# A change to a kernel

A Trainium2 kernel in raw Bass. Each change is traced through the code before it is run; then its result is given, and at the end why.

## The inputs

The reference program's inputs, by name, type and shape:

~~~text
x: float32 [128, 64, 128]
ctx_1024: float32 [128, 64, 128]
mask_BxS2_ik0: int32 [128, 64]
mask_BxSxS2_bf1: bool [128, 64, 64]
L0_xattn_Wq: float32 [128, 128]
L0_xattn_bq: float32 [128]
L0_xattn_Wk: float32 [128, 128]
L0_xattn_bk: float32 [128]
L0_xattn_Wv: float32 [128, 128]
L0_xattn_bv: float32 [128]
L0_xattn_Wo: float32 [128, 128]
L0_xattn_bo: float32 [128]
L0_ffn_Wr: float32 [128, 16]
L0_ffn_br: float32 [16]
L0_ffn_W1: float32 [16, 128, 256]
L0_ffn_b1: float32 [16, 256]
L0_ffn_W2: float32 [16, 256, 128]
L0_ffn_b2: float32 [16, 128]
L1_xattn_Wq: float32 [128, 128]
L1_xattn_Wkv: float32 [128, 256]
L1_xattn_Wo: float32 [128, 128]
L1_ffn_up: float32 [8, 256, 128]
L1_ffn_gate: float32 [8, 256, 128]
L1_ffn_down: float32 [8, 128, 256]
L1_ffn_router: float32 [8, 128]
L1_ffn_w_up_s: float32 [256, 128]
L1_ffn_w_gate_s: float32 [256, 128]
L1_ffn_w_down_s: float32 [128, 256]
~~~

## The kernel

This version passes the check below. Parts that the changes do not touch are left out, as marked.

~~~python
from contextlib import ExitStack
import concourse.bass as bass
from concourse import mybir
F32 = mybir.dt.float32
BF16 = mybir.dt.bfloat16
I32 = mybir.dt.int32
U32 = mybir.dt.uint32
U8 = mybir.dt.uint8
ALU = mybir.AluOpType
ACT = mybir.ActivationFunctionType
AX = mybir.AxisListType
P = 128
B, S, C = 128, 64, 128
TILES = B * S // P
GROUPS = TILES // 2
GT = 2 * P
# ... lines 17 to 21 left out
STRIPS = 4
# ... lines 23 to 27 left out
LEAD = 2
FINAL_ROW = 2 * C + 16
X_CHUNKS = 4
def needed(count):
    return not isinstance(count, int) or count > 0
def settle(eng, passed):
    eng.sem_inc(passed, 1)
def within(t, n):
    return not isinstance(t, int) or 0 <= t < n
def rounds(eng, body, n, first=1, last=1, start=0):
# ... lines 38 to 43 left out
def opening(nc, A, R):
    n = TILES // X_CHUNKS
    with ExitStack() as ctx:
        sem = lambda name: R.semaphore(nc, "op_" + name)
# ... lines 48 to 56 left out
        first = [(R.w0[n][:, :], A["a0_" + n]) for n in ("wk", "wq", "wv", "wo")]
# ... lines 58 to 64 left out
        def _(sp):
            for c in range(X_CHUNKS):
                tiles = slice(c * n, (c + 1) * n)
                if c == 1:
                    sp.wait_ge(w_loaded, 16 * len(first))
                sp.dma_start(R.x[:, tiles, :], R.xd[:, tiles, :]).then_inc(R.x_loaded[c], 16)
            for place, data in later:
                sp.dma_start(place, data).then_inc(R.later_loaded, 16)
        @block.scalar
        def _(act):
            for place, data in first:
                act.dma_start(place, data).then_inc(w_loaded, 16)
# ... lines 77 to 113 left out
        def _(dve):
# ... lines 115 to 119 left out
            dve.wait_ge(w_loaded, 16 * len(first))
# ... lines 121 to 133 left out
class Deviations:
    def __init__(self, nc, ctx, R, tag, first, last):
        sem = lambda name: R.semaphore(nc, f"{tag}_{name}")
        self.R, self.tiles = R, slice(first, last)
        self.half = ctx.enter_context(nc.sbuf_tensor(tag + "_half", [P, last - first], F32))
        self.link, self.var_done, self.sd_done, self.ready = sem("link"), sem("var_done"), sem("sd_done"), sem("rstd_ready")
    def first_half(self, dve):
# ... lines 141 to 145 left out
        dve.tensor_tensor(R.rstd[:, t], m2(0), m2(1), ALU.add).then_inc(link, 1)
# ... lines 147 to 149 left out
        dve.tensor_scalar(R.rstd[:, t], R.rstd[:, t], 1.0 / C, None, ALU.mult).then_inc(link, 1)
        dve.wait_ge(link, 6)
        dve.scalar_tensor_tensor(R.rstd[:, t], half[:, :], 0.25, R.rstd[:, t], ALU.mult, ALU.add).then_inc(self.var_done, 1)
    def second_half(self, dve):
        R, t = self.R, self.tiles
        dve.wait_ge(self.sd_done, 1)
        dve.reciprocal(R.rstd[:, t], R.rstd[:, t]).then_inc(self.ready, 1)
        dve.wait_ge(self.ready, 1)
    def on_scalar(self, act):
        t = self.tiles
        act.wait_ge(self.var_done, 1)
        act.activation(self.R.rstd[:, t], self.R.rstd[:, t], ACT.Sqrt, bias=self.R.eps[:, 0:1]).then_inc(self.sd_done, 1)
def layer0_attention(nc, A, R, N):
    NT, NG, E = TILES, GROUPS, N.experts
    CHUNKS = [8] * 6 + [4] * 4
    FIRST = [sum(CHUNKS[:c]) for c in range(len(CHUNKS) + 1)]
    LATE = 3
    CHOOSES = {FIRST[c + 1] // 2 - 1 + LATE: c for c in range(len(CHUNKS))}
    RANKED = [i + 2 if i < NG else i + 1 for i in CHOOSES]
    PLACES = [i + 1 if i <= NG else i for i in RANKED]
    LAST = NG + LATE
# ... lines 171 to 179 stand in the diff
        sem = lambda name: R.semaphore(nc, "a0_" + name)
        x_sb, ident, w = R.x, R.ident, R.w0
        ctxT = sb("ctxT", [P, 2, GT])
        xn, xnT = sb("xn", [P, 2, C]), sb("xnT", [P, GT])
        qx, kx = sb("qx", [P, 2, GT]), sb("kx", [P, 2, PER, GT])
# ... lines 185 to 188 left out
        ao, aoT = sb("ao", [P, 2, H0, D0]), sb("aoT", [P, GT])
        K = Ranks(nc, ctx, A, R, N, max(CHUNKS))
        DEV = Deviations(nc, ctx, R, "n0b", TILES // X_CHUNKS, TILES)
# ... lines 192 to 198 stand in the diff
        ps_o = ps("ps_o", [P, 512])
        o_cols = ps_o[:, 0:2 * H0 * (D0 + 1)].rearrange("p (u h c) -> p u h c", u=2, c=D0 + 1)
        l_ps = ps_o[:, 2 * H0 * (D0 + 1):2 * H0 * (D0 + 1) + 2 * E]
        y_ps = ps_o[:, 0:GT].rearrange("p (u c) -> p u c", u=2)
        first_rank = 2 * H0 * (D0 + 1) + 2 * E
        rank_ps = ps_o[:, first_rank:first_rank + (max(CHUNKS) + 1) * E].rearrange("p (t e) -> p t e", e=E)
        v_ps = ps_p[:, GT:2 * GT].rearrange("p (b j d) -> p b j d", b=4, d=D0)
        loaded = [sem(f"loaded{g}") for g in range(2)]
        passed, ones_made, earlier_made, zeros_made = sem("passed"), sem("ones_made"), sem("earlier_made"), sem("zeros_made")
        st0_done, slots_done, table_ready = sem("st0_done"), sem("slots_done"), sem("table_ready")
        xn_ready, xb_done, xk_done, xnT_ready, kx_ready = (sem(n) for n in ("xn_ready", "xb_done", "xk_done", "xnT_ready", "kx_ready"))
        qv_done, qv_ready = sem("qv_done"), sem("qv_ready")
        s_done, mx_done, d_ready, p_ready = sem("s_done"), sem("mx_done"), sem("d_ready"), sem("p_ready")
        t_done, t_evac, o_done = sem("t_done"), sem("t_evac"), sem("o_done")
# ... lines 213 to 219 stand in the diff
            def load(G, g):
                if needed(G - 1):
                    sp.wait_ge(qv_done, G - 1)
                sp.dma_start(ctxT[:, g, :], A["ctxT"][:, bass.ds(GT * G, GT)]).then_inc(loaded[g], 16)
            def body(i):
                for g in range(2):
                    load(2 * i + g, g)
# ... lines 227 to 232 left out
        def _(pool):
            def bias(G):
                pool.wait_ge(xn_ready, 2 * G + 2)
                settle(pool, passed)
                pool.tensor_tensor(x_sb[:, bass.ds(2 * G, 2), :], x_sb[:, bass.ds(2 * G, 2), :], R.bo[:, :, :], ALU.add).then_inc(xb_done, 1)
            def inverse(D):
                pool.wait_ge(ag_done, D + 1)
                settle(pool, passed)
                pool.tensor_scalar(var[:, :], mv[:, :, 1], EPS, None, ALU.add).then_inc(var_ready, 1)
# ... lines 242 to 247 stand in the diff
            for h in range(2):
                pool.memset(R.vx1[h * S:(h + 1) * S, :, :, P + h], 1.0).then_inc(ones_made, 1)
            pool.wait_ge(ones_made, 4)
# ... lines 251 to 259 left out
            def body(p, k, low):
                i = 2 * p + k
                if within(i + 2, NG):
# ... lines 263 to 268 stand in the diff
                tiles = min(MOST, max(placed, default=0) - sent)
                for t in range(sent, sent + tiles):
                    K.send(pool, max(c for c in range(len(CHUNKS)) if FIRST[c] <= t), t, t + 1)
                sent += tiles
                if i <= LAST:
                    body(i // 2, i % 2, i // 2)
            for t in range(sent, TILES):
                K.send(pool, max(c for c in range(len(CHUNKS)) if FIRST[c] <= t), t, t + 1)
            pool.wait_ge(K.sent, 16 * TILES * N.top)
        @block.vector
        def _(dve):
            def norm(G):
                if needed(G):
                    dve.wait_ge(xk_done, G)
                for u in range(2):
                    dve.tensor_scalar(xn[:, u, :], x_sb[:, 2 * G + u, :], R.mean[:, bass.ds(2 * G + u, 1)], R.rstd[:, bass.ds(2 * G + u, 1)],
                                      ALU.subtract, ALU.mult).then_inc(xn_ready, 1)
            def statistics(g, k):
                dve.wait_ge(x_done, g + 1)
                settle(dve, passed)
                for u in range(2):
                    dve.bn_stats(st[:, 2 * k + u, :], x_sb[:, 2 * g + u, :]).then_inc(st_done, 1)
            def aggregate(D):
                dve.wait_ge(st_done, 4 * D + 4)
                settle(dve, passed)
                for m in range(4):
                    last = dve.bn_aggr(mv[:, m, :], st[:, m, :])
# ... lines 296 to 306 stand in the diff
                return t.rearrange("p (s j) -> p s j", s=STRIPS)
            def peak(i, u):
                dve.tensor_reduce(by_strip(mx[:, u, :]), scores(u), AX.X, ALU.max).then_inc(mx_done, 1)
# ... lines 310 to 316 left out
            def shares(g):
                dve.wait_ge(o_done, g + 1)
                dve.reciprocal(rec[:, :, :], o_cols[:, :, :, D0]).then_inc(rec_done, 1)
                dve.wait_ge(rec_done, g + 1)
# ... lines 321 to 329 stand in the diff
                dve.wait_ge(xb_done, g + 1)
                dve.tensor_tensor(x_sb[:, bass.ds(2 * g, 2), :], y_ps, x_sb[:, bass.ds(2 * g, 2), :], ALU.add).then_inc(x_done, 1)
# ... lines 332 to 334 left out
            for t in range(n, TILES):
                if t % n == 0:
                    dve.wait_ge(R.x_loaded[t // n], 16)
                dve.bn_stats(R.stats[:, t, :], x_sb[:, t, :]).then_inc(st0_done, 1)
            dve.wait_ge(st0_done, TILES - n)
# ... lines 340 to 349 stand in the diff
                    statistics(i - 2, k)
                if scored:
                    dve.wait_ge(s_done, i + 1)
                    peak(i, 0)
                if k == 1 and routed:
                    aggregate(p - 1)
                if scored:
                    below(i, 0)
                if routed:
                    second_norm(i - LATE, p - 2 + k, k)
                if added:
                    shares(i - 1)
# ... lines 362 to 386 stand in the diff
            dve.wait_ge(table_ready, 1)
            K.keep_slots(dve, ps_s[0:1, 0, 0:2 * P])
        @block.scalar
        def _(act):
            def spread(G, g, heads):
                for j in heads:
                    last = act.activation(kx[:, g, j, :], ps_p[:, GT:2 * GT], ACT.Identity,
# ... lines 394 to 396 left out
            def turned(G):
                act.wait_ge(xk_done, G + 1)
                act.activation(xnT[:, :], ps_p[:, 0:GT], ACT.Copy).then_inc(xnT_ready, 1)
            def qv(G, g):
                act.wait_ge(qv_done, G + 1)
                for e in range(2):
                    rows = slice(e * S, (e + 1) * S)
                    act.activation(vx[rows, g, :, :, e, 0:D0], v_ps[rows], ACT.Copy)
                act.activation(qx[:, g, :], ps_p[:, 0:GT], ACT.Identity, bias=R.bq[:, 0:1]).then_inc(qv_ready, 1)
            def weigh(i, u):
                act.wait_ge(d_ready, 2 * i + u + 1)
                settle(act, passed)
                act.activation(pr[:, u, :, :], pr[:, u, :, :], ACT.Exp, scale=R.sharp[:, bass.ds(2 * i + u, 1)]).then_inc(p_ready, 1)
            def evacuate(i, u):
                for half in range(2):
                    js = slice(4 * half, 4 * half + 4)
                    act.wait_ge(t_done, 4 * i + 2 * u + half + 1)
                    act.activation(prT[:, u, js, :], ps_t[:, js, :], ACT.Copy).then_inc(t_evac, 1)
            turned(0)
# ... lines 416 to 424 stand in the diff
                    turned(i + 1)
                    spread(i + 1, 1 - k, range(0, 1))
                if within(i - 1, NG):
                    evacuate(i - 1, 1)
                if within(i + 1, NG):
                    spread(i + 1, 1 - k, range(1, PER))
                if within(i, NG):
                    weigh(i, 0)
                if routed:
                    act.wait_ge(rT_done, i - LATE + 1)
                    act.activation(xnT2[:, :], ps_t[:, 0:2, :].rearrange("p v q -> p (v q)"), ACT.Copy).then_inc(rT_ready, 1)
                if within(i - 1, NG):
                    act.wait_ge(aoT_done, i)
                    act.activation(aoT[:, :], ps_t[:, 4:6, :].rearrange("p v q -> p (v q)"), ACT.Copy).then_inc(aoT_ready, 1)
                if within(i + 1, NG):
# ... lines 440 to 446 stand in the diff
                pe.wait_ge(loaded[g], 16 * (use + 1))
                pe.wait_ge(xn_ready, 2 * G + 2)
                if needed(G):
                    pe.wait_ge(qv_ready, G)
                for u in range(2):
                    pe.transpose(ps_p[:, u * P:(u + 1) * P], xn[:, u, :], ident[:, :])
                pe.matmul(ps_p[:, GT:2 * GT], w["wk"][:, :], ctxT[:, g, :], start=True, stop=True).then_inc(xk_done, 1)
            def proj_qv(G, g):
                pe.wait_ge(xnT_ready, G + 1)
                pe.wait_ge(kx_ready, G + 1)
                for b in range(4):
                    for e in range(2):
                        pe.matmul(ps_p[e * S:(e + 1) * S, GT + b * S:GT + (b + 1) * S],
                                  ctxT[:, g, b * S:(b + 1) * S], w["wv"][:, e * S:(e + 1) * S], start=True, stop=True)
                pe.matmul(ps_p[:, 0:GT], w["wq"][:, :], xnT[:, :], start=True, stop=True).then_inc(qv_done, 1)
            def scores(i, g):
# ... lines 463 to 465 left out
                at = [(slice(32 * s, 32 * s + 32), slice(b * S, (b + 1) * S), s) for s in range(STRIPS) for b in range(2)]
# ... lines 467 to 478 left out
            def turn(i, u):
                pe.wait_ge(p_ready, 2 * i + u + 1)
                for half in range(2):
                    if u == 0 and half == 0 and needed(i - LATE + 1):
                        pe.wait_ge(rT_ready, i - LATE + 1)
# ... lines 484 to 490 left out
            def weighted(i, u, g):
                if u == 0 and needed(i):
                    pe.wait_ge(x_done, i)
                if u == 0 and needed(i + 1 - LATE):
                    pe.wait_ge(l_ready, i + 1 - LATE)
                for half in range(2):
                    pe.wait_ge(t_evac, 4 * i + 2 * u + half + 1)
                    for b in range(2):
                        for j in range(4 * half, 4 * half + 4):
                            rows = slice(b * S, (b + 1) * S)
                            last = pe.matmul(ps_o[rows, 144 * u + 18 * j:144 * u + 18 * j + 18], prT[:, u, j, rows],
                                             vx[:, g, 2 * u + b, j, :, :].rearrange("p e c -> p (e c)"), start=True, stop=True)
                if u == 1:
                    last.then_inc(o_done, 1)
# ... lines 505 to 532 stand in the diff
                    for u in range(2):
                        last = pe.transpose(ps_t[:, 4 + u, :], ao[:, u, :, :].rearrange("p h d -> p (h d)"), ident[:, :])
                    last.then_inc(aoT_done, 1)
                if within(i, NG):
# ... lines 537 to 543 stand in the diff
                        pe.wait_ge(l_ready, r)
                    if within(i - 1, NG):
                        pe.wait_ge(ao_ready, i)
                    else:
                        pe.wait_ge(x_done, NG)
# ... lines 549 to 557 stand in the diff
                        last = pe.matmul(y_ps[:, u, :], aoT[:, u * P:(u + 1) * P], w["wo"][:, :], start=True, stop=True)
# ... lines 559 to 565 stand in the diff
            last.then_inc(table_ready, 1)
def layer1_attention(nc, A, R, N):
    NG, NB, K = GROUPS, 4, N.top
    AHEAD = 3
    with ExitStack() as ctx:
        sb = lambda name, shape, dt=F32: ctx.enter_context(nc.sbuf_tensor("a1_" + name, shape, dt))
        ps = lambda name, shape: ctx.enter_context(nc.psum_tensor("a1_" + name, shape, F32))
        sem = lambda name: R.semaphore(nc, "a1_" + name)
# ... lines 574 to 576 left out
        comb, mv = sb("comb", [P, 2, 2, 6]), sb("mv", [P, 2, 2, 2])
        log_var, rstd = sb("log_var", [P, 2, 2]), sb("rstd", [P, 2, 2])
# ... lines 579 to 588 left out
        ps_xk, ps_qv, ps_s, ps_t, ps_o, ps_a, ps_y = (ps(n, [P, 512]) for n in ("xk", "qv", "s", "t", "o", "a", "y"))
# ... lines 590 to 595 left out
        hide_ready, passed = sem("hide_ready"), sem("passed")
# ... lines 597 to 603 left out
        def _(sp):
            def body(i):
                for g in range(NB):
                    G = NB * i + g
                    if needed(G - NB + 1):
                        sp.wait_ge(hide_ready, G - NB + 1)
                    if needed(G - NB + 1):
                        sp.wait_ge(qv_done, G - NB + 1)
                    sp.dma_start(ctxT[:, g, :], A["ctxT"][:, bass.ds(GT * G, GT)]).then_inc(loaded[g], 16)
                    sp.dma_start(mask[:, g, :, :], A["mask"].rearrange("(t p) k -> p t k", p=P)[:, bass.ds(2 * G, 2), :]).then_inc(loaded[g], 16)
            rounds(sp, body, NG // NB, last=0)
        @block.gpsimd
        def _(pool):
            clear_stale(pool, R)
            for t in range(TILES):
# ... lines 619 to 621 left out
                for k in range(K):
                    pool.indirect_dma_start(got[:, n, k, :], None, N.rows_out,
                                            bass.IndirectOffsetOnAxis(ap=N.pos_i[:, k, t:t + 1], axis=0)).then_inc(arrived[n], 16)
        @block.vector
        def _(dve):
# ... lines 627 to 654 left out
            dve.tensor_tensor(share[:, 1, :], N.best[:, :, 1], N.best[:, :, 0], ALU.subtract).then_inc(share_link, 1)
# ... lines 656 to 670 left out
            def body(i):
                for g in range(NB):
# ... lines 673 to 695 left out
                    if within(G - 2, NG):
# ... lines 697 to 699 left out
                        dve.tensor_tensor(R.x[:, t, :], ps_y[:, 0:GT].rearrange("p (u c) -> p u c", u=2), R.x[:, t, :], ALU.add).then_inc(x_done, 1)
# ... lines 701 to 726 left out
        def _(act):
            def deviation(G, m):
                act.wait_ge(var_done, G + 1)
                act.activation(log_var[:, m, :], mv[:, m, :, 1], ACT.Ln, bias=R.eps[:, 0:1]).then_inc(log_ready, 1)
                act.wait_ge(log_ready, G + 1)
                act.activation(rstd[:, m, :], log_var[:, m, :], ACT.Exp, scale=-0.5).then_inc(rstd_ready, 1)
            def xk(G, m):
                act.wait_ge(xk_done, G + 1)
                act.activation(xnT[:, :], ps_xk[:, 0:GT], ACT.Copy).then_inc(xnT_ready, 1)
# ... lines 736 to 760 left out
            def body(i):
                for g in range(NB):
                    G, m = NB * i + g, g % 2
                    if within(G, NG):
                        masks(G, g, i)
                    if within(G + 2, NG):
                        deviation(G + 2, m)
                    if within(G - 2, NG):
                        if needed(G - 1):
                            act.wait_ge(aoT_done, G - 1)
                        act.activation(aoT[:, :], ps_a[:, 0:GT], ACT.Copy).then_inc(aoT_ready, 1)
                    if within(G - 1, NG):
                        if needed(G):
                            act.wait_ge(t_done, G)
                        act.activation(prT[:, :, :], ps_t[:, 0:GT].rearrange("p (u q) -> p u q", u=2), ACT.Copy).then_inc(prT_ready, 1)
                    if within(G + 1, NG):
                        qv(G + 1, (g + 1) % NB)
                    if within(G, NG):
                        act.wait_ge(d_ready, G + 1)
                        act.activation(pr[:, m, :, :, :], pr[:, m, :, :, :], ACT.Exp, scale=D1 ** -0.5).then_inc(p_ready, 1)
                    if within(G + 2, NG):
                        xk(G + 2, m)
# ... lines 783 to 785 left out
        def _(pe):
            def proj_xk(G, g, use):
# ... lines 788 to 793 left out
                pe.matmul(ps_xk[:, GT:2 * GT], w["wk"][:, :], ctxT[:, g, :], start=True, stop=True).then_inc(xk_done, 1)
# ... lines 795 to 860 left out
def end_phase(nc, R):
    numbers = sorted(s.num for s in R.semaphores)
    first = 0
    for n in range(1, len(numbers) + 1):
        if n == len(numbers) or numbers[n] != numbers[n - 1] + 1:
            R.stale.append(range(numbers[first], numbers[n - 1] + 1))
            first = n
# ... lines 868 to 875 left out
class Routing:
    REGION = B * S + SLOT
    def __init__(self, nc, ctx, tag, experts, top, width, final=False):
        sb = lambda name, shape, dt=F32: ctx.enter_context(nc.sbuf_tensor(f"{tag}_{name}", shape, dt))
        self.tag, self.experts, self.top, self.width = tag, experts, top, width
# ... lines 881 to 891 left out
        self.best = sb("best", [P, TILES, 8])
        self.hit = sb("hit", [P, top, TILES, experts], BF16)
        self.pos = sb("pos", [P, top, TILES])
        self.pos_i = sb("pos_i", [P, top, TILES], I32)
# ... lines 896 to 898 left out
class Ranks:
    def __init__(self, nc, ctx, A, R, N, most):
        sb = lambda name, shape, dt=F32: ctx.enter_context(nc.sbuf_tensor(f"{N.tag}r_{name}", shape, dt))
# ... lines 902 to 910 stand in the diff
        self.start, self.base = sb("start", [P, E]), sb("base", [P, E])
        self.rank, self.prod = sb("rank", [P, most, E]), sb("prod", [P, most, E])
# ... lines 913 to 919 left out
        self.ew_loaded, self.ws_loaded, self.link, self.kept = sem("ew_loaded"), sem("ws_loaded"), sem("link"), sem("kept")
        self.chosen_ready, self.ranked, self.read, self.routed = (sem(n) for n in ("chosen_ready", "ranked", "read", "routed"))
        self.sent, self.tail_ready, self.cleared = sem("sent"), sem("tail_ready"), sem("cleared")
    def load_weights(self, sp, shared):
        A, N, tag = self.A, self.N, self.N.tag
# ... lines 925 to 936 left out
    def clear_tails(self, sp, blank):
        N = self.N
# ... lines 939 to 943 left out
        for first in range(0, N.experts, 4):
            rows = self.nc.values_load_multi_w_load_instructions(
                self.tail[0:1, first:first + 4], engines=[mybir.EngineType.SP], min_val=0, max_val=N.last_row)[1]
            for row in rows:
                sp.dma_start(N.rows_in[bass.ds(row, SLOT), :].rearrange("(p u) c -> p u c", p=P), blank).then_inc(self.cleared, 16)
        sp.wait_ge(self.cleared, 16 * clears)
        sp.wait_ge(self.ew_loaded, 16 * self.loads)
    def send(self, pool, c, first, last):
        N = self.N
        pool.wait_ge(self.routed, c + 1)
        pool.wait_ge(self.kept, (last + 1) // 2)
        for t in range(first, last):
            for k in range(N.top):
                pool.indirect_dma_start(N.rows_in, bass.IndirectOffsetOnAxis(ap=N.pos_i[:, k, t:t + 1], axis=0),
                                        self.xn_all[:, t, :], None).then_inc(self.sent, 16)
    def rank_matmuls(self, pe, rank_ps, c, n):
        pe.wait_ge(self.chosen_ready, c + 1)
        E, chosen = self.N.experts, self.chosen
        pe.matmul(rank_ps[:, 0:n, :], self.R.earlier[:, :], chosen[:, 0:n, :], start=True, stop=False, skip_group_check=True)
        for t in range(n):
            last = pe.matmul(rank_ps[:, t + 1:n + 1, :], self.R.ones[:, :], chosen[:, t:t + 1, :].broadcast_to([P, n - t, E]),
                             start=False, stop=(t == n - 1), skip_group_check=True)
        last.then_inc(self.ranked, 1)
    def step(self, dve, *instructions):
        for x in instructions:
            x.then_inc(self.link, 1)
        self.links += len(instructions)
        dve.wait_ge(self.link, self.links)
    def over_tiles(self, t, n):
        return t.rearrange("p (a e) -> p a e", a=1).broadcast_to([P, n, self.N.experts])
    def begin(self, dve):
        step, R, N, E = self.step, self.R, self.N, self.N.experts
        step(dve, dve.tensor_copy(self.e_f[:, :], R.count[:, 0:E]), dve.tensor_copy(self.slot_f[:, :], R.count[:, 0:N.slots]),
# ... lines 977 to 989 stand in the diff
            dve.tensor_tensor(self.chosen[:, 0:n, :], N.hit[:, 0, tiles, :], N.hit[:, 1, tiles, :], ALU.add).then_inc(self.chosen_ready, 1)
        else:
            dve.tensor_copy(self.chosen[:, 0:n, :], N.hit[:, 0, tiles, :]).then_inc(self.chosen_ready, 1)
    def read_ranks(self, dve, rank_ps, c, n):
        dve.wait_ge(self.ranked, c + 1)
        self.step(dve, dve.tensor_tensor(self.rank[:, 0:n, :], rank_ps[:, 0:n, :], self.over_tiles(self.base[:, :], n), ALU.add))
# ... lines 996 to 1002 stand in the diff
            step(dve, dve.tensor_copy(N.pos_i[:, k, tiles], N.pos[:, k, tiles]))
        dve.sem_inc(self.routed, 1)
    def positions(self, dve, rank_ps, c, first, n):
        self.read_ranks(dve, rank_ps, c, n)
        self.places(dve, c, first, n)
    def starts(self, dve):
        E = self.N.experts
        step = lambda *instructions: self.step(dve, *instructions)
        base, start, need, shift, cnt_i = self.base, self.start, self.need, self.shift, self.cnt_i
        dve.tensor_copy(self.tail[:, :], base[:, :]).then_inc(self.tail_ready, 1)
        step(dve.tensor_tensor(need[:, :], base[:, :], start[:, :], ALU.subtract))
        step(dve.tensor_scalar(cnt_i[:, :], need[:, :], float(SLOT - 1), None, ALU.add))
        step(dve.tensor_scalar(cnt_i[:, :], cnt_i[:, :], SLOT.bit_length() - 1, None, ALU.arith_shift_right))
# ... lines 1016 to 1024 left out
    def slot_experts(self, dve):
        N, E = self.N, self.N.experts
        step = lambda *instructions: self.step(dve, *instructions)
# ... lines 1028 to 1034 left out
    def slot_rows(self, dve):
        N, E = self.N, self.N.experts
        step = lambda *instructions: self.step(dve, *instructions)
# ... lines 1038 to 1045 left out
    def slots_by_partition(self, dve):
        N, E, pair = self.N, self.N.experts, self.by_partition
        step = lambda *instructions: self.step(dve, *instructions)
# ... lines 1049 to 1057 left out
        N = self.N
        dve.tensor_copy(N.slot_e[0:1, LEAD:], turned[:, 0:N.slots])
        dve.tensor_copy(N.slot_row[0:1, :], turned[:, P:P + N.slots])
def route_and_share(nc, A, R, N):
    E = N.experts
    STEPS, FOUR, CHUNK, RING = TILES // 4, 4 * P, 16, 9
    CHOSEN_AT = {CHUNK // 4 * (c + 1) - 1: c for c in range(TILES // CHUNK)}
    RANKED_AT = {g + 1: c for g, c in CHOSEN_AT.items()}
    LAST_RANK = max(RANKED_AT)
    with ExitStack() as ctx:
        sb = lambda name, shape, dt=F32: ctx.enter_context(nc.sbuf_tensor(f"f1r_{name}", shape, dt))
        ps = lambda name, shape: ctx.enter_context(nc.psum_tensor(f"f1r_{name}", shape, F32))
        sem = lambda name: R.semaphore(nc, f"f1r_{name}")
        wr, br = R.router["f1"]
        K = Ranks(nc, ctx, A, R, N, CHUNK)
# ... lines 1073 to 1080 left out
        rank_ps = ps_r[:, 0:(CHUNK + 1) * E].rearrange("p (t e) -> p t e", e=E)
        made, blank_ready, ids_ready, away_ready = sem("made"), sem("blank_ready"), sem("ids_ready"), sem("away_ready")
        xn_ready, xT_done, xT_ready = sem("xn_ready"), sem("xT_done"), sem("xT_ready")
        l_done, l_ready = sem("l_done"), sem("l_ready")
# ... lines 1085 to 1092 left out
        def _(pool):
# ... lines 1094 to 1101 left out
            pool.wait_ge(K.sent, 16 * TILES * N.top)
        @block.scalar
        def _(act):
            def norm(a):
                if a == 0:
                    act.wait_ge(away_ready, 1)
                for t in range(4 * a, 4 * a + 4):
                    act.activation(rows[:, t, 0:C], R.x[:, t, :], ACT.Identity, scale=R.rstd[:, t:t + 1], bias=away[:, t:t + 1]).then_inc(xn_ready, 1)
# ... lines 1110 to 1128 left out
        def _(dve):
            D.first_half(dve)
            D.second_half(dve)
            dve.scalar_tensor_tensor(away[:, :], R.mean[:, :], -1.0, R.rstd[:, :], ALU.mult, ALU.mult).then_inc(away_ready, 1)
# ... lines 1133 to 1135 left out
            for G in range(GROUPS + 1):
                m = G % 2
                if G < STEPS:
                    dve.wait_ge(l_done, G + 1)
                    at = 4 * G % CHUNK
                    dve.tensor_tensor(K.logits[:, at:at + 4, :], ps_l[:, 0:4 * E].rearrange("p (u e) -> p u e", u=4),
                                      br[:, :].rearrange("p (a e) -> p a e", a=1).broadcast_to([P, 4, E]), ALU.add).then_inc(l_ready, 1)
# ... lines 1143 to 1148 left out
                if G > 0:
                    t = slice(2 * G - 2, 2 * G)
                    dve.wait_ge(y_done, G)
                    dve.tensor_tensor(rows[:, t, C:2 * C], ps_y[:, 0:GT].rearrange("p (u c) -> p u c", u=2), R.x[:, t, :], ALU.add).then_inc(K.kept, 1)
                if G in RANKED_AT:
                    c = RANKED_AT[G]
# ... lines 1155 to 1161 stand in the diff
                if G == LAST_RANK + 3:
                    K.slot_experts(dve)
                if G == LAST_RANK + 5:
                    K.slot_rows(dve)
        @block.tensor
        def _(pe):
            def turn(a):
# ... lines 1169 to 1171 left out
                for u in range(4):
                    last = pe.transpose(ps_x[:, u * P:(u + 1) * P], rows[:, 4 * a + u, 0:C], R.ident[:, :])
                last.then_inc(xT_done, 1)
            def router(a):
                pe.wait_ge(xT_ready, a + 1)
                if needed(a):
                    pe.wait_ge(l_ready, a)
                for u in range(4):
                    last = pe.matmul(ps_l[:, u * E:(u + 1) * E], xnT[:, a % RING, u * P:(u + 1) * P], wr[:, :], start=True, stop=True)
                last.then_inc(l_done, 1)
            def gate_and_up(G):
                m, at = G % 2, G % 2 * GT
# ... lines 1184 to 1191 left out
            def down(G):
                pe.wait_ge(h_ready, G + 1)
                if needed(G):
                    pe.wait_ge(K.kept, G)
# ... lines 1196 to 1213 left out
def experts(nc, A, R, N, gated, out=None):
# ... lines 1215 to 1220 left out
    with ExitStack() as ctx:
        sb = lambda name, shape, dt=F32: ctx.enter_context(nc.sbuf_tensor(f"{tag}e_{name}", shape, dt))
        ps = lambda name, shape: ctx.enter_context(nc.psum_tensor(f"{tag}e_{name}", shape, F32))
        sem = lambda name: R.semaphore(nc, f"{tag}e_{name}")
# ... lines 1225 to 1248 left out
        def _(sp):
            def body(i):
                rows = table(N.slot_row[0:1, bass.ds(NB * i, NB)], NB, mybir.EngineType.SP, N.last_row)
                for n in range(NB):
                    J = NB * i + n
                    if needed(J - NB + 1):
                        sp.wait_ge(y_ready if N.final else xT_done, J - NB + 1)
                    sp.dma_start(x[:, n, :, :], N.rows_in[bass.ds(rows[n], SLOT), :].rearrange("(p u) c -> p u c", p=P)).then_inc(loaded[n], 16)
            rounds(sp, body, NS // NB, last=0)
        @block.gpsimd
        def _(pool):
            clear_stale(pool, R)
            def body(i, summed):
                for n in range(NB):
                    J = NB * i + n
                    pool.wait_ge(y_ready, J + 1)
                    if N.final:
                        for u in range(T):
                            pool.indirect_dma_start(rows_of_out, bass.IndirectOffsetOnAxis(ap=ids[:, n, u:u + 1], axis=0), y[:, n, u, :], None,
                                                    bounds_check=B * S - 1, oob_is_err=False).then_inc(stored[n], 16)
                    else:
                        pool.dma_start(N.rows_out[bass.ds(SLOT * J, SLOT), :].rearrange("(p u) c -> p u c", p=P), y[:, n, :, :]).then_inc(stored[n], 16)
                        if summed and n % 2 == 1:
                            t = bass.ds(NB * i + n - 1, 2)
                            pool.tensor_tensor(R.x[:, t, :], R.x[:, t, :], N.xn_all[:, t, :], ALU.add).then_inc(x2_done, 1)
# ... lines 1274 to 1287 left out
        def _(dve):
            def weights(J, n, e):
# ... lines 1290 to 1293 left out
                dve.tensor_copy(w[:, n, :], N.w[:, bass.ds(e, 1), :].rearrange("p a c -> p (a c)")).then_inc(w_ready, 1)
            def body(i):
                ahead = min(NB, NS - NB * i - LEAD) if isinstance(i, int) else NB
                if ahead > 0:
                    e = table(N.slot_e[0:1, bass.ds(NB * i + 2 * LEAD, ahead)], ahead, mybir.EngineType.DVE, N.experts - 1)
                for n in range(NB):
                    J, m = NB * i + n, n % 2
                    if gated and within(J, NS):
                        dve.wait_ge(g_ready, J + 1)
                        if needed(J - 1):
                            dve.wait_ge(y_done, J - 1)
                        dve.tensor_tensor(hT[:, m, :, :], ps_h[m][:, 0:HALVES, :], hg[:, :, :], ALU.mult).then_inc(h_ready, 1)
                    if within(J - 1, NS):
                        l = (n - 1) % NB
                        if needed(J):
                            dve.wait_ge(y_done, J)
                        if needed(16 * STORES * (i if n else i - 1)):
                            dve.wait_ge(stored[l], 16 * STORES * (i if n else i - 1))
                        results = ps_y[1 - m][:, 0:SLOT].rearrange("p (u c) -> p u c", c=C)
                        if N.final:
                            dve.tensor_copy(ids[:, l, :], x[:, l, :, 2 * C])
                            dve.tensor_tensor(y[:, l, :, :], results, x[:, l, :, C:2 * C], ALU.add).then_inc(y_ready, 1)
                        else:
                            bias = w[:, l, B2:B2 + C].rearrange("p (a c) -> p a c", a=1).broadcast_to([P, T, C])
                            dve.tensor_tensor(y[:, l, :, :], results, bias, ALU.add).then_inc(y_ready, 1)
                    if within(J + LEAD, NS):
                        weights(J + LEAD, (n + LEAD) % NB, e[n])
            first = table(N.slot_e[0:1, LEAD:2 * LEAD], LEAD, mybir.EngineType.DVE, N.experts - 1)
# ... lines 1322 to 1341 left out
            def body(i):
                for n in range(NB):
                    J, m = NB * i + n, n % 2
                    if within(J + 1, NS):
                        turned(J + 1, 1 - m)
                    act.wait_ge(h_done, J + 1)
                    if gated:
                        if needed(J):
                            act.wait_ge(h_ready, J)
                        act.activation(hg[:, :, :], ps_h[m][:, HALVES:2 * HALVES, :], ACT.Silu).then_inc(g_ready, 1)
                    else:
                        if needed(J - 1):
                            act.wait_ge(y_done, J - 1)
                        for j in range(HALVES):
                            last = act.activation(hT[:, m, j, :], ps_h[m][:, j, :], ACT.Gelu, bias=w[:, n, B1 + j:B1 + j + 1])
                        last.then_inc(h_ready, 1)
# ... lines 1358 to 1369 left out
            def body(i):
                for n in range(NB):
                    J, m = NB * i + n, n % 2
                    if within(J + 1, NS):
                        turn(J + 1, (n + 1) % NB, i + (n + 1) // NB)
                    if within(J, NS):
                        pe.wait_ge(xT_ready, J + 1)
                        pe.wait_ge(w_ready, J + 1)
                        if needed(J - 1):
                            pe.wait_ge(h_ready, J - 1)
                        for j in range(H // P):
                            last = pe.matmul(ps_h[m][:, j, :], w[:, n, j * P:(j + 1) * P], xT[:, m, :], start=True, stop=True)
                        last.then_inc(h_done, 1)
                    if within(J - 1, NS):
                        l = (n - 1) % NB
                        if needed(J):
                            pe.wait_ge(h_ready, J)
                        if needed(J - 2):
                            pe.wait_ge(y_ready, J - 2)
                        for u in range(T):
                            for j in range(HALVES):
                                last = pe.matmul(ps_y[1 - m][:, u * P:(u + 1) * P], hT[:, 1 - m, j, u * P:(u + 1) * P],
                                                 w[:, l, H + j * C:H + (j + 1) * C], start=(j == 0), stop=(j == HALVES - 1))
                        last.then_inc(y_done, 1)
# ... lines 1394 to 1397 left out
        sb = lambda name, shape, dt=F32: ctx.enter_context(nc.sbuf_tensor(name, shape, dt))
        self.semaphores, self.stale = [], []
        self.x = sb("x_sb", [P, TILES, C])
        self.stats = sb("stats", [P, TILES, 6])
        self.mean, self.rstd = sb("mean", [P, TILES]), sb("rstd", [P, TILES])
        self.ident = sb("ident", [P, P])
# ... lines 1404 to 1453 left out
def program(nc, A, out):
    with ExitStack() as ctx:
        R = Resident(nc, ctx, A)
        opening(nc, A, R)
        with ExitStack() as layer:
            N = Routing(nc, layer, "f0", E0, 2, FF + HALVES * C + HALVES + C)
            with ExitStack() as rows:
                N.xn_all = rows.enter_context(nc.sbuf_tensor("f0_xn_all", [P, TILES, C], F32))
# ... lines 1462 to 1476 left out
def kernel(**inputs):
# ... lines 1478 to 1481 left out
    A = {n[3:]: nc.dram_tensor(n, a.shape, mybir.dt.from_np(a.dtype), kind="ExternalInput").ap() for n, a in arrays.items()}
# ... lines 1483 to 1486 left out
~~~

## The check

Each version is built for the chip and then run in the instruction-level simulator with its race detector on. The run must end, and the outputs must be finite and agree with the reference within bounds. A version can fail by a data race, a semaphore race, a deadlock, NaN or inf, wrong values, a read of memory that it has not written, or a refusal by the build. The simulator fills memory that was never written with NaN and refuses most reads of bytes that still belong to an earlier tile.

## Change 1, to the kernel above

~~~diff
--- before.py
+++ after.py
@@ -171,9 +171,16 @@
     assert FIRST[-1] == NT
     def place(G):
         return slice(2 * G - max(f for f in FIRST if f <= 2 * G), 2 * G + 2 - max(f for f in FIRST if f <= 2 * G))
-    def passes(body, first=0, last=LAST):
-        for i in range(first, last + 1):
-            body(i // 2, i % 2, i // 2)
+    EARLY, QUAD, QUADS = 6, 4, 6
+    QUADS_END = EARLY + QUAD * QUADS
+    def passes(eng, body):
+        for i in range(EARLY):
+            body(i // 2, i % 2, i, None)
+        with eng.Fori(0, QUADS) as q:
+            for at in range(EARLY, EARLY + QUAD):
+                body(QUAD // 2 * q + at // 2, at % 2, at, q)
+        for i in range(QUADS_END, LAST + 1):
+            body(i // 2, i % 2, i, None)
     with ExitStack() as ctx:
         sb = lambda name, shape, dt=F32: ctx.enter_context(nc.sbuf_tensor("a0_" + name, shape, dt))
         ps = lambda name, shape: ctx.enter_context(nc.psum_tensor("a0_" + name, shape, F32))
@@ -192,7 +199,7 @@
         (wr, br) = R.router["f0"]
         st, mv = sb("st", [P, 4, 6]), sb("mv", [P, 4, 2])
         var, rstd = sb("var", [P, 4]), sb("rstd", [P, 4])
-        xnT2 = sb("xnT2", [P, GT])
+        xn2, xnT2 = sb("xn2", [P, 2, 2, C]), sb("xnT2", [P, GT])
         ps_s = ps("ps_s", [P, STRIPS, 512])
         ps_t = ps("ps_t", [P, PAIRS, P])
         ps_p = ps("ps_p", [P, 512])
@@ -213,7 +220,7 @@
         rec_done, ao_ready, aoT_done, aoT_ready = sem("rec_done"), sem("ao_ready"), sem("aoT_done"), sem("aoT_ready")
         y_done, x_done = sem("y_done"), sem("x_done")
         st_done, ag_done, var_ready, rstd_ready = sem("st_done"), sem("ag_done"), sem("var_ready"), sem("rstd_ready")
-        rT_done, rT_ready, l_done, l_ready = (sem(n) for n in ("rT_done", "rT_ready", "l_done", "l_ready"))
+        xn2_ready, rT_done, rT_ready, l_done, l_ready = (sem(n) for n in ("xn2_ready", "rT_done", "rT_ready", "l_done", "l_ready"))
         block = ctx.enter_context(nc.Block(no_gpsimd_drain=True))
         @block.sync
         def _(sp):
@@ -242,6 +249,9 @@
                 pool.wait_ge(var_ready, D + 1)
                 settle(pool, passed)
                 pool.tensor_tensor(rstd[:, :], var[:, :], R.minus_half[:, :], ALU.pow).then_inc(rstd_ready, 1)
+            def keep(r, m):
+                pool.wait_ge(xn2_ready, r + 1)
+                pool.tensor_copy(K.xn_all[:, 2 * r:2 * r + 2, :], xn2[:, m, :, :]).then_inc(K.kept, 1)
             pool.memset(R.vx1[:, :, :, :], 0.0).then_inc(ones_made, 1)
             pool.memset(R.ones[:, :], 1.0).then_inc(ones_made, 1)
             pool.wait_ge(ones_made, 2)
@@ -263,6 +273,8 @@
                     bias(i + 2)
                 if k == 1 and low >= 1 and within(i - LATE, NG):
                     inverse(p - 1)
+                if i >= LATE and within(i - LATE, NG):
+                    keep(i - LATE, 1 - k)
             MOST, sent = 3, 0
             for i in range(LAST + 2):
                 placed = [FIRST[c + 1] for c in range(len(CHUNKS)) if PLACES[c] < i]
@@ -296,11 +308,14 @@
                 last.then_inc(ag_done, 1)
             def second_norm(r, D, k):
                 dve.wait_ge(rstd_ready, D + 1)
+                if needed(r - 1):
+                    dve.wait_ge(rT_done, r - 1)
+                    dve.wait_ge(K.kept, r - 1)
                 for u in range(2):
                     m = 2 * (1 - k) + u
-                    last = dve.tensor_scalar(K.xn_all[:, 2 * r + u, :], x_sb[:, 2 * r + u, :], mv[:, m, 0:1], rstd[:, m:m + 1],
+                    last = dve.tensor_scalar(xn2[:, 1 - k, u, :], x_sb[:, 2 * r + u, :], mv[:, m, 0:1], rstd[:, m:m + 1],
                                              ALU.subtract, ALU.mult)
-                last.then_inc(K.kept, 1)
+                last.then_inc(xn2_ready, 1)
             def scores(u):
                 return ps_s[:, :, u * PER * S:(u + 1) * PER * S].rearrange("p s (j k) -> p s j k", j=PER)
             def by_strip(t):
@@ -321,9 +336,9 @@
                 dve.tensor_tensor(ao[:, :, :, :], o_cols[:, :, :, 0:D0],
                                   rec[:, :, :].rearrange("p u (h a) -> p u h a", a=1).broadcast_to([P, 2, H0, D0]),
                                   ALU.mult).then_inc(ao_ready, 1)
-            def keep_logits(r):
+            def keep_logits(r, low):
                 dve.wait_ge(l_done, r + 1)
-                dve.tensor_tensor(K.logits[:, place(r), :], l_ps.rearrange("p (u e) -> p u e", u=2),
+                dve.tensor_tensor(K.logits[:, place(low), :], l_ps.rearrange("p (u e) -> p u e", u=2),
                                   br[:, :].rearrange("p (a e) -> p a e", a=1).broadcast_to([P, 2, E]), ALU.add).then_inc(l_ready, 1)
             def add_output(g):
                 dve.wait_ge(y_done, g + 1)
@@ -340,10 +355,18 @@
             DEV.first_half(dve)
             K.begin(dve)
             DEV.second_half(dve)
-            def body(p, k, low):
+            links = {}
+            def body(p, k, at, q):
                 i = 2 * p + k
                 scored, added = within(i, NG), within(i - 1, NG)
-                routed = 2 * low + k >= LATE and within(i - LATE, NG)
+                routed = at >= LATE and within(i - LATE, NG)
+                if at == EARLY:
+                    links["before"] = K.links
+                    K.links = K.PER_QUAD * q + links["before"]
+                if at == QUADS_END:
+                    K.links = links["before"] + K.PER_QUAD * QUADS
+                number = lambda c: c if q is None else q
+                first = lambda c: FIRST[c] if q is None else 2 * QUAD * q
                 if within(i + 2, NG):
                     norm(i + 2)
                 if within(i - 2, NG):
@@ -362,25 +385,26 @@
                 if scored:
                     peak(i, 1)
                     below(i, 1)
-                if LATE < i <= NG + LATE:
+                if LATE < at <= NG + LATE:
                     dve.wait_ge(l_ready, i - LATE)
-                    K.best_of(dve, 2 * (i - LATE - 1), place(i - LATE - 1))
-                if i - 1 in CHOOSES:
-                    c = CHOOSES[i - 1]
-                    K.choose(dve, FIRST[c], CHUNKS[c])
+                    settle(dve, passed)
+                    K.best_of(dve, place(at - LATE - 1), passed)
+                if at - 1 in CHOOSES:
+                    c = CHOOSES[at - 1]
+                    K.choose(dve, first(c), CHUNKS[c])
                 for c in range(len(CHUNKS)):
-                    if PLACES[c] == i != RANKED[c]:
-                        K.places(dve, c, FIRST[c], CHUNKS[c])
+                    if PLACES[c] == at != RANKED[c]:
+                        K.places(dve, c, first(c), CHUNKS[c])
                 if added:
                     add_output(i - 1)
                 if routed:
-                    keep_logits(i - LATE)
+                    keep_logits(i - LATE, at - LATE)
                 for c in range(len(CHUNKS)):
-                    if RANKED[c] == i:
-                        K.read_ranks(dve, rank_ps, c, CHUNKS[c])
-                    if PLACES[c] == i == RANKED[c]:
-                        K.places(dve, c, FIRST[c], CHUNKS[c])
-            passes(body)
+                    if RANKED[c] == at:
+                        K.read_ranks(dve, rank_ps, number(c), CHUNKS[c])
+                    if PLACES[c] == at == RANKED[c]:
+                        K.places(dve, c, first(c), CHUNKS[c])
+            passes(dve, body)
             K.starts(dve)
             K.slots_by_partition(dve)
             dve.sem_inc(slots_done, 1)
@@ -416,9 +440,9 @@
             spread(0, 0, range(PER))
             qv(0, 0)
             DEV.on_scalar(act)
-            def body(p, k, low):
+            def body(p, k, at, q):
                 i = 2 * p + k
-                routed = 2 * low + k >= LATE and within(i - LATE, NG)
+                routed = at >= LATE and within(i - LATE, NG)
                 if within(i - 1, NG):
                     weigh(i - 1, 1)
                 if within(i + 1, NG):
@@ -440,7 +464,7 @@
                     qv(i + 1, 1 - k)
                 if within(i, NG):
                     evacuate(i, 0)
-            passes(body)
+            passes(act, body)
         @block.tensor
         def _(pe):
             def proj_xk(G, g, use):
@@ -505,28 +529,29 @@
             proj_xk(0, 0, 0)
             proj_qv(0, 0)
             proj_xk(1, 1, 0)
-            def body(p, k, low):
+            def body(p, k, at, q):
                 i = 2 * p + k
                 r = i - LATE
-                routed = 2 * low + k >= LATE and within(r, NG)
+                routed = at >= LATE and within(r, NG)
+                number = lambda pass_: RANKED.index(pass_) if q is None else q
                 if within(i, NG):
                     scores(i, k)
-                if i - 1 in RANKED and not within(i - 1, NG):
-                    pe.wait_ge(K.read, RANKED.index(i - 1) + 1)
+                if at - 1 in RANKED and not within(i - 1, NG):
+                    pe.wait_ge(K.read, number(at - 1) + 1)
                 if within(i - 1, NG):
                     turn(i - 1, 1)
-                    if i - 1 in RANKED:
-                        pe.wait_ge(K.read, RANKED.index(i - 1) + 1)
+                    if at - 1 in RANKED:
+                        pe.wait_ge(K.read, number(at - 1) + 1)
                     weighted(i - 1, 0, 1 - k)
-                    if i in RANKED:
-                        K.rank_matmuls(pe, rank_ps, RANKED.index(i), CHUNKS[RANKED.index(i)])
+                    if at in RANKED:
+                        K.rank_matmuls(pe, rank_ps, number(at), CHUNKS[RANKED.index(at)])
                     weighted(i - 1, 1, 1 - k)
                 if within(i + 1, NG):
                     proj_qv(i + 1, 1 - k)
                 if routed:
-                    pe.wait_ge(K.kept, r + 1)
+                    pe.wait_ge(xn2_ready, r + 1)
                     for v in range(2):
-                        last = pe.transpose(ps_t[:, v, :], K.xn_all[:, 2 * r + v, :], ident[:, :])
+                        last = pe.transpose(ps_t[:, v, :], xn2[:, 1 - k, v, :], ident[:, :])
                     last.then_inc(rT_done, 1)
                 if within(i - 1, NG):
                     pe.wait_ge(ao_ready, i)
@@ -537,7 +562,7 @@
                     turn(i, 0)
                 if routed:
                     pe.wait_ge(rT_ready, r + 1)
-                    if r == 0:
+                    if at == LATE:
                         pe.wait_ge(R.later_loaded, 16 * R.later)
                         pe.wait_ge(earlier_made, 1)
                     if needed(r):
@@ -549,9 +574,9 @@
                     for v in range(2):
                         last = pe.matmul(l_ps[:, v * E:(v + 1) * E], xnT2[:, v * P:(v + 1) * P], wr[:, :], start=True, stop=True)
                     last.then_inc(l_done, 1)
-                if i in RANKED and not within(i - 1, NG):
+                if at in RANKED and not within(i - 1, NG):
                     pe.wait_ge(l_ready, min(r + 1, NG))
-                    K.rank_matmuls(pe, rank_ps, RANKED.index(i), CHUNKS[RANKED.index(i)])
+                    K.rank_matmuls(pe, rank_ps, number(at), CHUNKS[RANKED.index(at)])
                 if within(i - 1, NG):
                     pe.wait_ge(aoT_ready, i)
                     for u in range(2):
@@ -559,7 +584,7 @@
                     last.then_inc(y_done, 1)
                 if within(i + 2, NG):
                     proj_xk(i + 2, k, p + 1)
-            passes(body)
+            passes(pe, body)
             pe.wait_ge(slots_done, 1)
             for column in range(2):
                 last = pe.matmul(ps_s[0:1, 0, column * P:(column + 1) * P], K.by_partition[:, column:column + 1], ident[:, :], start=True, stop=True)
@@ -902,9 +927,10 @@
         sem = lambda name: R.semaphore(nc, f"{N.tag}r_{name}")
         E, K = N.experts, N.top
         self.nc, self.A, self.R, self.N, self.links = nc, A, R, N, 0
+        self.PER_QUAD = 4 * 4 + 4 + 2 + 6
         self.xn_all = sb("xn_all", [P, TILES, N.row]) if N.final else N.xn_all
         self.logits = sb("logits", [P, most, E])
-        self.index = sb("index", [P, most, 8], U32)
+        self.index, self.bests = sb("index", [P, most, 8], U32), sb("bests", [P, most, 8])
         self.index_f = sb("index_f", [P, most, K])
         self.chosen = sb("chosen", [P, most, E], BF16)
         self.e_f = sb("e_f", [P, E])
@@ -977,13 +1003,16 @@
              dve.tensor_copy(self.slot_p[:, :], R.index_i[:, :]))
         step(dve, dve.tensor_scalar(self.start[:, :], self.e_f[:, :], float(N.REGION), None, ALU.mult))
         step(dve, dve.tensor_copy(self.base[:, :], self.start[:, :]))
-    def best_of(self, dve, first, places):
-        tiles = list(enumerate(range(places.start, places.stop)))
-        self.step(dve, *[dve.max(self.N.best[:, first + u, :], self.logits[:, t, :]) for u, t in tiles])
-        self.step(dve, *[dve.max_index(self.index[:, t, :], self.N.best[:, first + u, :], self.logits[:, t, :]) for u, t in tiles])
+    def best_of(self, dve, places, passed=None):
+        tiles = range(places.start, places.stop)
+        self.step(dve, *[dve.max(self.bests[:, t, :], self.logits[:, t, :]) for t in tiles])
+        if passed is not None:
+            settle(dve, passed)
+        self.step(dve, *[dve.max_index(self.index[:, t, :], self.bests[:, t, :], self.logits[:, t, :]) for t in tiles])
     def choose(self, dve, first, n):
-        step, N, tiles = self.step, self.N, slice(first, first + n)
-        step(dve, dve.tensor_copy(self.index_f[:, 0:n, :], self.index[:, 0:n, 0:N.top]))
+        step, N, tiles = self.step, self.N, bass.ds(first, n)
+        step(dve, dve.tensor_copy(self.index_f[:, 0:n, :], self.index[:, 0:n, 0:N.top]),
+             dve.tensor_copy(N.best[:, tiles, :], self.bests[:, 0:n, :]))
         step(dve, *[dve.tensor_tensor(N.hit[:, k, tiles, :], self.over_tiles(self.e_f[:, :], n),
                                       self.index_f[:, 0:n, k:k + 1].broadcast_to([P, n, N.experts]), ALU.is_equal) for k in range(N.top)])
         if N.top == 2:
@@ -996,7 +1025,7 @@
         self.step(dve, dve.tensor_tensor(self.base[:, :], rank_ps[:, n, :], self.base[:, :], ALU.add))
         dve.sem_inc(self.read, 1)
     def places(self, dve, c, first, n):
-        step, N, tiles = self.step, self.N, slice(first, first + n)
+        step, N, tiles = self.step, self.N, bass.ds(first, n)
         for k in range(N.top):
             step(dve, dve.tensor_tensor(self.prod[:, 0:n, :], N.hit[:, k, tiles, :], self.rank[:, 0:n, :], ALU.mult))
             step(dve, dve.tensor_reduce(N.pos[:, k, tiles], self.prod[:, 0:n, :], AX.X, ALU.add))
@@ -1155,7 +1184,7 @@
                     K.positions(dve, rank_ps, c, CHUNK * c, CHUNK)
                 if G in CHOSEN_AT:
                     dve.wait_ge(l_ready, G + 1)
-                    K.best_of(dve, CHUNK * CHOSEN_AT[G], slice(0, CHUNK))
+                    K.best_of(dve, slice(0, CHUNK))
                     K.choose(dve, CHUNK * CHOSEN_AT[G], CHUNK)
                 if G == LAST_RANK + 1:
                     K.starts(dve)
~~~

### Trace

**1. The hunks, in order.**
- `passes`: passes 0–5 unrolled, a `Fori` of 6 quads of 4 passes, then 30–35 unrolled; bodies receive `at` and `q`.
- New SBUF tile `xn2` [P,2,2,C]; new semaphore `xn2_ready`.
- Pool: `keep(r, m)` copies `xn2` to `K.xn_all`, increments `K.kept`; called with `(i - LATE, 1 - k)`.
- `second_norm`: waits `rT_done`, `K.kept` ≥ r−1, writes `xn2`, increments `xn2_ready`.
- `keep_logits`: place from `low`.
- DVE body: `K.links` rewritten at `EARLY` and `QUADS_END`; `number`, `first`; `settle` before `best_of`.
- ACT, PE bodies: `at`, `q`; PE transposes `xn2` after `xn2_ready`.
- `Ranks`: `PER_QUAD` = 28, tile `bests`, `best_of` writes `bests`, `choose` copies it to `N.best`; `bass.ds` slices.
- `route_and_share`: new `best_of` call.

**2. Constants.** NG = 32, LAST = 35, QUADS_END = 30. FIRST = 0, 8, …, 48, 52, 56, 60, 64. CHOOSES keys: 6, 10, 14, 18, 22, 26, 28, 30, 32, 34. RANKED: 8, 12, 16, 20, 24, 28, 30, 32, 33, 35. PLACES: 9, 13, 17, 21, 25, 29, 31, 33, 33, 35. In the loop i = 4q + at, with at in 6..9, so i runs 6..29.

**3. Chunks in the loop.** `at - 1 in CHOOSES` holds at at = 7: i = 4q+7, chunk q, `first` = 8q = FIRST[q], size 8. RANKED hits at = 8, PLACES at = 9, both chunk q. Are old events lost? Keys 6..26 choose at 7..27, and key 28 chooses chunk 6 at i = 29. In the loop i = 29 is q = 5, at = 9; `at - 1` = 8 is not in CHOOSES. After the loop at = 30 tests 29, also absent. So `K.choose` for chunk 6 (tiles 48–51) is never emitted.

**4. Following the lost choose.** `chosen_ready` is incremented once per `choose`. Loop: six, so 6 after i = 27. Epilogue: at = 31, 33, 35 choose chunks 7, 8, 9, giving 7, 8, 9.
- PE at = 30: `at in RANKED`, `number(30)` = 6, `pe.wait_ge(self.chosen_ready, c + 1)` needs 7. The seventh increment comes from DVE pass 31.
- DVE pass 30: `add_output(29)` waits `y_done` ≥ 30. PE gives that late in pass 30, after `K.rank_matmuls`, which sits between `weighted(29, 0)` and `weighted(29, 1)`.
- Earlier still in DVE pass 30, `shares(29)` waits `o_done` ≥ 30, incremented by `weighted(29, 1)`, which is behind the rank wait.
- DVE therefore cannot leave pass 30, and PE cannot pass its wait until DVE reaches pass 31. This is a cycle on every schedule. Even apart from it, chunk 9 needs 10 increments and only 9 exist.

Whether the run reaches pass 30 without an earlier fault is the next question.

**5. Link count.** Per quad: `best_of` in each of four passes, 2 + 2 = 4 links, 16 in all. `choose`: 2 copies + `N.top` = 2 compares, 4. `read_ranks`: 2. `places`: 3 steps × 2 = 6, by the three printed steps per k. Total 28 = `PER_QUAD`. At at = 6, `K.links` = 28q + before; at 30 it is before + 168, equal to the increments really made. The waits in `step` match in the loop and after it.

**6. Places in `K.logits`.** In the loop r = 4q + at − 3. For at = 7, 8, 9, r = 4q+4.. and `place(4)`, `place(5)`, `place(6)` give 0:2, 2:4, 4:6; at = 6 gives `place(3)` = 6:8. For r ≤ 23 this equals the old `place(r)`. At q = 5: r = 24 → old 0:2, new 0:2; r = 25 → 2:4 both; r = 26 (tile 52, FIRST 52) → old 0:2, new `place(6)` = 4:6. Then at = 30 runs `best_of(place(26))` = 0:2 and reads the logits of group 24. This is a wrong-value fault on written memory, seen only in outputs, which the hang precedes. `best_of` in the loop covers groups 4q+2..4q+5, up to 25, where places agree.

**7. `xn2` slots.** `second_norm(r, …, k)` writes slot 1−k with r = i−3, so the slot is r mod 2. PE reads `xn2[:, 1 - k]` and Pool `keep(i - LATE, 1 - k)` in the same pass: same slot. Read after write: both wait `xn2_ready` ≥ r+1, carried by the last of the two writes on DVE. Reuse: group r overwrites r−2; `rT_done` ≥ r−1 and `K.kept` ≥ r−1 cover both readers of r−2. In the loop r ≥ 3, so the counts are ≥ 2. Closed by those two waits.

**8. Pool order and cycles.** Pool pass i: sends first, then `bias(i+2)`, `inverse`, `keep(i−3)`. `keep` waits for DVE `second_norm` of pass i, which needs `rstd_ready` from `inverse` in the same or the previous Pool pass, ahead of `keep`. DVE pass i needs `K.kept` ≥ i−4, given by Pool pass i−2. `K.send` waits `kept` ≥ (t+2)//2 for tiles of chunks with PLACES < i; for chunk 0, at i = 10, kept ≥ 4 at most, given at pass 6. `xn_all` is read by the DMA only after that wait on the copy's own increment. No cycle before pass 30.

**9. `bests`.** Written by `max` per place, read by `max_index` after `step`, and by `choose` for 0:n. For chunk 0, places 0:2..6:8 are written at i = 4, 5, 6, 7, with `best_of` ahead of `choose` at 7. All written before the read. The next `max` onto 0:2 at i = 8 follows the `step` wait inside `choose`. In `route_and_share`, `best_of(slice(0, 16))` then `choose` fill all 16.

**10. PE waits in the loop.** `at - 1 in RANKED` at at = 9 waits `K.read` ≥ q+1, given by DVE at at = 8. `rank_matmuls` waits `chosen_ready` ≥ q+1 from at = 7. `at == LATE` is pass 3, unrolled. `within` is true for register values, and i+2 ≤ 31 keeps every group in range.

**11. Build.** New SBUF: `xn2` 2 KiB, `bests` 256 B or 512 B per partition; small. Inside `Fori` the DVE uses register indices such as `x_sb[:, 2 * G + u, :]`, `bass.ds(first, n)` and register wait counts; other phases use these forms through `rounds`, whose lines are left out. The Trainium skill does not say how many registers such a loop may consume, so a refusal is possible but not shown. `max` and `max_index` operands are now static. No narrow PSUM write at a register offset is added.

**12. Weighing.** The missing `choose` for chunk 6 leaves PE in pass 30 waiting for `chosen_ready` ≥ 7 while DVE waits in `shares(29)` for `o_done` ≥ 30: certain on every schedule. The misplaced logits of group 26 rank below, since the run would not end. A build refusal over registers is only possible. The forecast is a deadlock at pass 30.

Verdict before the run: it deadlocks (chance of passing: 2 in 100).

### Result

The version deadlocked.

~~~text
DeadlockException: Deadlock detected!
simulate(): machine quiescent with 52 timeline(s) still parked — deadlock:
  core 0 I-1153: parked on SemWait { wait: SyncWait { sync_type: semaphore, id: 161, ant_name: Some("a0_ag_done"), wait_mode: sem_ge_imm, wait_value: Some(15), wait_reg: None }, receive_overhead_ns: 8 }
  core 0 I-2162: parked on SemWait { wait: SyncWait { sync_type: semaphore, id: 153, ant_name: Some("a0_o_done"), wait_mode: sem_ge_imm, wait_value: Some(30), wait_reg: None }, receive_overhead_ns: 7 }
  core 0 I-2884: parked on SemWait { wait: SyncWait { sync_type: semaphore, id: 165, ant_name: Some("a0_rT_done"), wait_mode: sem_ge_imm, wait_value: Some(28), wait_reg: None }, receive_overhead_ns: 8 }
[cut]
~~~

## Trying a fix

Steps 3 and 4 found it: `choose` for chunk 6 is lost. `a0_o_done` at 30 is `shares(29)`; `a0_rT_done` at 28 and `a0_ag_done` at 15 wait behind it. PE's line is cut. `QUADS` must exclude irregular passes, which also mends step 6.

~~~diff
--- before.py
+++ after.py
@@ -172,5 +172,5 @@
     def place(G):
         return slice(2 * G - max(f for f in FIRST if f <= 2 * G), 2 * G + 2 - max(f for f in FIRST if f <= 2 * G))
-    EARLY, QUAD, QUADS = 6, 4, 6
+    EARLY, QUAD, QUADS = 6, 4, 5
     QUADS_END = EARLY + QUAD * QUADS
     def passes(eng, body):
~~~

The loop now runs passes 6 to 25, chunks 0 to 4. Passes 26 to 35 are unrolled, so chunks 5 to 9 are chosen at 27, 29, 31, 33 and 35, and `chosen_ready` reaches 10. Group 26 gets place 0:2. The link count resumes at before + 140, five quads of 28. Register use is unchanged. The risk is a race or a wrong value in the tail, which the deadlock hid; the loop itself already ran. Chance of passing: 82 in 100.

The patched version passed the check.

The run confirms that both losses, pass 29's `choose` and group 26's place, are gone together; neither was tested alone, and nothing ran on a chip. The patch cures the fault and adds no wait. It gives up one of six quads: passes 26–29 are unrolled again. Lowering `QUADS` is not the only way: seven chunks of 8 and two of 4 in `CHUNKS` would, by the printed arithmetic, also fit six quads; that was not run.

## Why change 1 failed

The rule comes from the code: the loop tests events against `at` = 6..9, so it emits only what repeats every four passes. `CHUNKS = [8] * 6 + [4] * 4` breaks that period inside six quads. Before the change, `i - 1 in CHOOSES` and `place(i - LATE - 1)` were worked out for each unrolled pass, so an irregular pass was served like any other. A chip would hang too (not run): the Trainium skill, "Debugging Trainium Hangs", names unsatisfiable semaphore waits as a cause.

The trace in hindsight. Steps 3 and 4 decided it.

The second fault, in step 6 (group 26's logits written to 4:6 but read from 0:2), is absent from the patched version, where pass 29 is unrolled and uses `place(26)`. Its effect on outputs was never seen in a run.

Step 11 rested on the left-out lines of `rounds`. Its doubt about registers is settled, since the version built and ran. Reaching pass 30, and then the pass of the patched version, agree with the 28 links per quad counted in step 5.

To carry over. When unrolled passes are folded into a hardware loop whose events are looked up by position within the body, list the event passes of the old schedule and check that each one inside the loop's range, the last trip above all, still fires and uses the same place. Either end the loop before the period of the schedule changes, or make the schedule keep its period over the whole loop.
